# A change to a kernel

A Trainium2 kernel in raw Bass. Each change is traced through the code before it is run; then its result is given, and at the end why.

## The inputs

From the reference program:

~~~python
kernel_name = 'mk_seq_preln_d1_jaxref_r8_93ebb0'
_drawn_inputs = setup_inputs
def setup_inputs(seed: int=0):
    np.random.seed(seed)
    _w = jnp.asarray
    def _L0_attn_setup():
        import jax, jax.numpy as jnp
        import numpy as np
        from jax import lax
        N_EMBD = 128
        N_HEAD = 16
        HEAD_DIM = N_EMBD // N_HEAD
        EPS = 1e-06
        B, T = (4, 256)
        def _feature_map(x):
            return jax.nn.elu(x) + 1.0
        key = jax.random.key(seed)
        ks = jax.random.split(key, 5)
        scale = 1.0 / np.sqrt(N_EMBD)
        return {'x': jax.random.normal(ks[0], (B, T, N_EMBD), jnp.float32), 'W_attn': jax.random.normal(ks[1], (N_EMBD, 3 * N_EMBD), jnp.float32) * scale, 'b_attn': jax.random.normal(ks[2], (3 * N_EMBD,), jnp.float32) * 0.01, 'W_proj': jax.random.normal(ks[3], (N_EMBD, N_EMBD), jnp.float32) * scale, 'b_proj': jax.random.normal(ks[4], (N_EMBD,), jnp.float32) * 0.01}
    _L0_attn_in = _L0_attn_setup()
    def _L0_ffn_setup():
        import jax, jax.numpy as jnp
        import numpy as np
        B, S, D = (4, 256, 128)
        EXP = 4
        H = EXP * D
        E = 8
        TOP_K = 2
        key = jax.random.key(seed)
        ks = jax.random.split(key, 8)
        scale1 = 1.0 / np.sqrt(D)
        scale2 = 1.0 / np.sqrt(H)
        x = jax.random.normal(ks[0], (B, S, D), dtype=jnp.float32)
        W1 = jax.random.uniform(ks[1], (E, D, H), jnp.float32, -scale1, scale1)
        b1 = jax.random.uniform(ks[2], (E, H), jnp.float32, -scale1, scale1)
        W2 = jax.random.uniform(ks[3], (E, H, D), jnp.float32, -scale2, scale2)
        b2 = jax.random.uniform(ks[4], (E, D), jnp.float32, -scale2, scale2)
        Wr = jax.random.uniform(ks[5], (D, E), jnp.float32, -scale1, scale1)
        br = jax.random.uniform(ks[6], (E,), jnp.float32, -scale1, scale1)
        return {'input_emb': x, 'W1': W1, 'b1': b1, 'W2': W2, 'b2': b2, 'Wr': Wr, 'br': br}
    _L0_ffn_in = _L0_ffn_setup()
    _d = {'L0_attn_x': _L0_attn_in['x'], 'L0_attn_W_attn': _L0_attn_in['W_attn'], 'L0_attn_b_attn': _L0_attn_in['b_attn'], 'L0_attn_W_proj': _L0_attn_in['W_proj'], 'L0_attn_b_proj': _L0_attn_in['b_proj'], 'L0_ffn_W1': _L0_ffn_in['W1'], 'L0_ffn_b1': _L0_ffn_in['b1'], 'L0_ffn_W2': _L0_ffn_in['W2'], 'L0_ffn_b2': _L0_ffn_in['b2'], 'L0_ffn_Wr': _L0_ffn_in['Wr'], 'L0_ffn_br': _L0_ffn_in['br']}
    _x0 = _d['L0_attn_x']
    _d['L0_attn_x'] = jax.random.normal(jax.random.fold_in(jax.random.key(seed), 1), (16, 256, 128), dtype=_x0.dtype)
    del _x0
    return _d
def setup_inputs(seed=0):
    import zlib
    import numpy as np
    out = dict(_drawn_inputs(seed))
    spreads = {}
    factors = {'L0_attn_b_attn': 3.594, 'L0_attn_b_proj': 3.761, 'L0_ffn_b1': 3.826, 'L0_ffn_b2': 3.225}
    for name, (base, spread) in spreads.items():
        noise = np.random.default_rng([zlib.crc32(name.encode()), seed]).standard_normal(out[name].shape)
        drawn = base * np.exp(spread * noise) if base else spread * noise
        out[name] = jnp.asarray(drawn.astype(out[name].dtype))
    for name, factor in factors.items():
        out[name] = (out[name] * factor).astype(out[name].dtype)
    return out
~~~

## The kernel

This version passes the check below. Parts that the changes do not touch are left out, as marked.

~~~python
from contextlib import ExitStack
import concourse.bass as bass
from concourse import mybir
F32 = mybir.dt.float32
F16 = mybir.dt.float16
BF16 = mybir.dt.bfloat16
I32 = mybir.dt.int32
ALU = mybir.AluOpType
ACT = mybir.ActivationFunctionType
AX = mybir.AxisListType
def block_kernel(nc, x_d, wqkv_d, bqkv_d, wproj_d, bproj_d, w1_d, b1_d, w2_d, b2_d, wr_d, br_d, out_d):
    P = 128
    SEQS, T, D = x_d.shape
    NT = SEQS * T // P
    U = SEQS
    TPU = T // P
    H, DH = 16, D // 16
    E, _, HID = w1_d.shape
    HC = HID // P
    LN_EPS, DEN_EPS = 1e-5, 1e-6
    LOADS = 4
    TPL = NT // LOADS
    UPL = TPL // TPU
    assert TPU == 2 and D == P and U == 16
    NPL = DH + 1
    PLB = 3
    KVN = DH * D
    RING = 2
    X_SCALE = 2.0 ** 4
    W_TOP = 2.0 ** 9
    H_TOP = 2.0 ** 14
    B_ROWS = 96
    AHEAD = 4
    TOP = 2
    GPB = 2
    SLOTS = GPB * P
    NBLK = TOP * NT // GPB + E - 1
    REGION = NT * P
    ROW = D + 2
    YROWS = TOP * NT * P
    GROUPS = [3, 3, 3, 2, 2, 2, 1]
    NG = len(GROUPS)
    G_U0 = [sum(GROUPS[:g]) for g in range(NG)]
    G_LAST = [G_U0[g] + GROUPS[g] - 1 for g in range(NG)]
# ... lines 45 to 47 left out
    SCATTERS = 2 * NT
    W_CHUNK = 2
    XG = 4
    Y_LOADS = 8
    TPY = NT // Y_LOADS
    xv = x_d.rearrange("s (a p) d -> p (s a) d", p=P)
    ov = out_d.rearrange("s (a p) d -> p (s a) d", p=P)
    x_rows = nc.dram_tensor("x_rows", [E * REGION + SLOTS, ROW], F32).ap()
    y_rows = nc.dram_tensor("y_rows", [YROWS + NBLK * SLOTS + 1, D], F32).ap()
    b2_parts = nc.dram_tensor("b2_parts", [3, E, D], BF16).ap()
    yv = y_rows[0:YROWS, :].rearrange("(p t c) d -> p t c d", p=P, c=TOP)
    with ExitStack() as ctx:
        def sb(name, shape, dt=F32):
            return ctx.enter_context(nc.sbuf_tensor(name, shape, dt))
        def sem(name):
            return ctx.enter_context(nc.semaphore(name))
        ps = ctx.enter_context(nc.psum_tensor("ps", [P, 8, 512], F32))
# ... lines 65 to 79 left out
        bias_qk = sb("bias_qk", [B_ROWS, TPU, 2 * D], BF16)
        bias_v = sb("bias_v", [B_ROWS, TPU, D], BF16)
        bproj = sb("bproj", [P, D])
# ... lines 83 to 89 left out
        ident = sb("ident", [P, P])
        tri = sb("tri", [P, P])
        ones = sb("ones", [P, P])
# ... lines 93 to 124 left out
        picked = sb("picked", [P, NT + NG + 1, E], F16)
        prod = sb("prod", [P, TOP, max(GROUPS) * TPU, E])
        pos_f = sb("pos_f", [P, TOP, NT])
        pos_i = sb("pos_i", [P, TOP, NT], I32)
        sc = sb("sc", [P, 24])
        wm = sb("wm", [P, 2, E])
        cnt8 = sb("cnt8", [P, 2, E])
        cnt_i = sb("cnt_i", [P, E], I32)
        t8 = sb("t8", [P, 4, 2, E])
        t1 = sb("t1", [P, 16])
        diag = sb("diag", [P, 5, NBLK])
        table_i = sb("table_i", [P, 2, NBLK], I32)
        table_f = sb("table_f", [P, 3, NBLK])
# ... lines 138 to 145 left out
        def places(region):
            at = [0]
            def place(n, dt=F32):
                words = n if dt in (F32, I32) else n // 2
                at[0] += words
                assert at[0] <= region.shape[1]
                piece = region[:, at[0] - words:at[0]]
                return piece if dt == F32 else piece.bitcast(dt)
            return place
        in_xs = places(xs[0:B_ROWS].rearrange("p b t d -> p (b t d)"))
        bias_in, bias_rest = in_xs(3 * D), in_xs(3 * D)
        in_xsT = places(xsT[0:B_ROWS].rearrange("p b t -> p (b t)"))
        bias_high, bias_mid = in_xsT(3 * D, BF16), in_xsT(3 * D, BF16)
# ... lines 159 to 169 left out
        x_in = [sem(f"x_in{g}") for g in range(LOADS)]
# ... lines 171 to 173 left out
        small_in = [sem(f"small_in{g}") for g in range(7)]
        const_done = sem("const_done")
# ... lines 176 to 179 left out
        chain = sem("chain")
        bias_done = sem("bias_done")
        xb_done = sem("xb_done")
        bn_done = sem("bn_done")
        stats_done = sem("stats_done")
        rstd_done = sem("rstd_done")
        shift_done = sem("shift_done")
        norm_done = sem("norm_done")
        xT_done = sem("xT_done")
        xT_out = sem("xT_out")
        qkv_done = sem("qkv_done")
        exp_done = sem("exp_done")
        v_done = sem("v_done")
        phi_done = sem("phi_done")
        wmax_done = sem("wmax_done")
        wall_done = sem("wall_done")
        scale_done = sem("scale_done")
        wcast_done = sem("wcast_done")
        wlo_done = sem("wlo_done")
        b1T_done = sem("b1T_done")
        b1T_out = sem("b1T_out")
        b1s_done = sem("b1s_done")
# ... lines 202 to 208 left out
        y_done = sem("y_done")
# ... lines 210 to 249 left out
        mix_half = sem("mix_half")
        mix_done = sem("mix_done")
        out_done = sem("out_done")
        block = ctx.enter_context(nc.Block())
        def tiles(t, u):
            return t[:, u * TPU:(u + 1) * TPU]
        def tiles_of(g):
            return slice(G_U0[g] * TPU, (G_LAST[g] + 1) * TPU)
        def group_tiles(g):
            return GROUPS[g] * TPU
        def slots_of(g):
            first = G_U0[g] * TPU + g
            return slice(first, first + group_tiles(g) + 1)
        def turns_before(g):
            return sum(2 if n > 2 else 1 for n in GROUPS[:g])
        def scattered_by(n, c):
            return 16 * len(range(c, n, TOP))
        @block.sync
        def _(sp):
            for g in range(LOADS):
                sp.dma_start(x[:, g * TPL:(g + 1) * TPL, :], xv[:, g * TPL:(g + 1) * TPL, :]).then_inc(x_in[g], 16)
            sp.dma_start(wf[:, 0, :].rearrange("p (e h) -> p e h", e=E), w1_d.rearrange("e d h -> d e h")).then_inc(w1_in, 16)
            sp.dma_start(wf[:, 1, :].rearrange("p (e c d) -> p e c d", e=E, c=HC),
                         w2_d.rearrange("e (c p) d -> p e c d", p=P)).then_inc(w2_in, 16)
            sp.wait_ge(empty_done, 1)
            for e in range(E + 1):
                sp.dma_start(x_rows[e * REGION:e * REGION + SLOTS, :].rearrange("(p g) w -> p g w", g=GPB),
                             empty[:, :, :]).then_inc(empty_out, 16)
            sp.wait_ge(b2_done, 1)
            sp.dma_start(b2_parts.rearrange("r e d -> e r d"), b2hml[:, :, :]).then_inc(b2_in, 16)
            sp.wait_ge(b2_in, 16)
            sp.dma_start(b2p[:, :, :], b2_parts).then_inc(b2_in, 16)
            sp.wait_ge(table_done, 2)
            for c in range(TOP):
                sp.wait_ge(x_scattered[c], 16 * NT)
            regs = [sp.alloc_register(name=f"row{j}") for j in range(XG)]
            for n in range(NBLK):
                b = n % XG
                sp.load(regs[b:b + 1], table_i[0:1, 0, n:n + 1])
                row = sp.snap(regs[b], min_val=0, max_val=E * REGION)
                if n >= XG:
                    sp.wait_ge(turn_done, n - XG + 1)
                    sp.wait_ge(yid_done, n - XG + 1)
                sp.dma_start(xg_w[:, b, :], x_rows[bass.ds(row, SLOTS), :].rearrange("(p g) w -> p (g w)", g=GPB)
                             ).then_inc(loaded[b], 16)
            for b in range(XG):
                sp.wait_ge(y_scattered[b], 16 * GPB * len(range(b, NBLK, XG)))
            for g in range(Y_LOADS):
                gt = slice(g * TPY, (g + 1) * TPY)
                sp.dma_start(yg[:, gt], yv[:, gt]).then_inc(y_in[g], 16)
            for g in range(Y_LOADS):
                gt = slice(g * TPY, (g + 1) * TPY)
                sp.wait_ge(mix_done, g + 1)
                sp.dma_start(ov[:, gt, :], x[:, gt, :]).then_inc(out_done, 16)
            sp.wait_ge(out_done, 16 * Y_LOADS)
        @block.gpsimd
        def _(pool):
            nc.gpsimd.memset(ident[:], 0.0).then_inc(pchain, 1)
            nc.gpsimd.memset(ones[:], 1.0).then_inc(pchain, 1)
            nc.gpsimd.memset(neghalf[:], -0.5).then_inc(const_done, 1)
            nc.gpsimd.memset(neg1[:], -1.0).then_inc(const_done, 1)
            nc.gpsimd.memset(ones_b[:], 1.0).then_inc(const_done, 1)
            nc.gpsimd.memset(bias_qk[:], 0.0).then_inc(const_done, 1)
            nc.gpsimd.memset(bias_v[:], 0.0).then_inc(const_done, 1)
            pool.wait_ge(pchain, 2)
            nc.gpsimd.affine_select(out=ident[:], in_=ident[:], compare_op=ALU.not_equal, fill=1.0, base=0,
                                    pattern=[[-1, P]], channel_multiplier=1).then_inc(const_done, 1)
            nc.gpsimd.affine_select(out=tri[:], in_=ones[:], compare_op=ALU.is_ge, fill=0.0, base=0,
                                    pattern=[[1, P]], channel_multiplier=-1).then_inc(const_done, 1)
            def layer_norm_1(g):
                gt = slice(g * TPL, (g + 1) * TPL)
                pool.wait_ge(const_done, 7)
                pool.wait_ge(stats_done, g + 1)
                nc.gpsimd.tensor_tensor(rstd[:, 0, gt], lnt[:, 4, gt], neghalf[:, gt], ALU.pow).then_inc(rstd_done, 1)
                pool.wait_ge(rstd_done, g + 1)
                nc.gpsimd.tensor_tensor(shift[:, 0, gt], lnt[:, 3, gt], rstd[:, 0, gt], ALU.mult).then_inc(shift_done, 1)
            layer_norm_1(0)
            layer_norm_1(1)
            nc.gpsimd.memset(empty[:, :, :], 0.0).then_inc(empty_done, 1)
            nc.gpsimd.memset(ones3[:], 1.0).then_inc(late_done, 1)
            nc.gpsimd.memset(ones_h[:], 1.0).then_inc(late_done, 1)
            nc.gpsimd.memset(picked[:, 0, :], 0.0).then_inc(late_done, 1)
            nc.gpsimd.iota(ints[:, 0:E], [[1, E]], base=0, channel_multiplier=0).then_inc(late_done, 1)
            nc.gpsimd.iota(col_i[:], [[0, 1]], base=0, channel_multiplier=1).then_inc(late_done, 1)
            pool.wait_ge(late_done, 5)
            nc.gpsimd.tensor_copy(iota[:], ints[:, 0:E]).then_inc(late_done, 1)
            nc.gpsimd.tensor_copy(col[:], col_i[:]).then_inc(late_done, 1)
            nc.gpsimd.tensor_copy(ident_h[:], ident[:]).then_inc(late_done, 1)
            nc.gpsimd.affine_select(out=before_h[:], in_=ones_h[:], compare_op=ALU.is_ge, fill=0.0, base=-1,
                                    pattern=[[1, P]], channel_multiplier=-1).then_inc(late_done, 1)
            pool.wait_ge(late_done, 9)
            nc.gpsimd.tensor_scalar(iota8[:], iota[:], float(-E), None, ALU.add).then_inc(late_done, 1)
            nc.gpsimd.tensor_scalar(base_h[:, :, :], iota[0:1, :].unsqueeze(1).broadcast_to([1, max(GROUPS) * TPU, E]),
                                    float(REGION), None, ALU.mult).then_inc(late_done, 1)
            nc.gpsimd.iota(ints[:, :], [[TOP, NT]], base=0, channel_multiplier=TOP * NT).then_inc(late_done, 1)
            pool.wait_ge(late_done, 12)
            nc.gpsimd.tensor_copy(rows[:, :, D], ints[:, :]).then_inc(late_done, 1)
            nc.gpsimd.iota(slot_i[:, :, :], [[SLOTS, NBLK], [1, GPB]], base=0, channel_multiplier=GPB).then_inc(late_done, 1)
            pool.wait_ge(late_done, 14)
            nc.gpsimd.tensor_copy(slot_f[:, :], slot_i[:, 0, :]).then_inc(late_done, 1)
            nc.gpsimd.tensor_scalar(spare[:, :, :], slot_i[:, :, :], float(YROWS), None, ALU.add).then_inc(late_done, 1)
            def add_bproj(g):
                gt = slice(g * TPL, (g + 1) * TPL)
                pool.wait_ge(small_in[1], 16)
                pool.wait_ge(norm_done, (g + 1) * UPL)
                nc.gpsimd.tensor_tensor(x[:, gt], x[:, gt], bproj[:, :].unsqueeze(1).broadcast_to([P, TPL, D]),
                                        ALU.add).then_inc(xb_done, 1)
            layer_norm_1(2)
            add_bproj(0)
            layer_norm_1(3)
            for g in range(1, LOADS):
                add_bproj(g)
            def kv_products(u):
                pool.wait_ge(phi_done, u + 1)
                pool.wait_ge(v_done, u + 1)
                if u >= RING:
                    pool.wait_ge(pfx_done, (u - RING + 1) * TPU)
                for a in range(TPU):
                    t = u * TPU + a
                    k = qk[:, t, D:2 * D].rearrange("p (h i) -> p h i", i=DH)
                    vt = v[:, t, :].rearrange("p (h j) -> p j h", j=DH)
                    nc.gpsimd.tensor_tensor(kvt[:, u % RING, a].rearrange("p (j h i) -> p j h i", j=DH, i=DH),
                                            k.unsqueeze(1).broadcast_to([P, DH, H, DH]),
                                            vt.unsqueeze(3).broadcast_to([P, DH, H, DH]), ALU.mult).then_inc(kv_done, 1)
            def weights_low(n):
                e = n // 2
                pool.wait_ge(wcast_done, 2 * n + 2)
                if n % 2 == 0:
                    nc.gpsimd.tensor_tensor(w1l[:, e], wf[:, 0, e * HID:(e + 1) * HID], w1h[:, e], ALU.subtract).then_inc(wlo_done, 1)
                else:
                    ec = slice(e * HC, (e + 1) * HC)
                    nc.gpsimd.tensor_tensor(w2p[:, ec, 1], wf2[:, ec], w2p[:, ec, 0], ALU.subtract).then_inc(wlo_done, 1)
            def layer_norm_2(g):
                gt = tiles_of(g)
                pool.wait_ge(stats2_done, g + 1)
                nc.gpsimd.tensor_tensor(rstd[:, 1, gt], lnt[:, 4, gt], neghalf[:, gt], ALU.pow).then_inc(rstd2_done, 1)
                pool.wait_ge(rstd2_done, g + 1)
                nc.gpsimd.tensor_tensor(shift[:, 1, gt], lnt[:, 3, gt], rstd[:, 1, gt], ALU.mult).then_inc(shift2_done, 1)
            def scatter_x(n):
                t, c = n // TOP, n % TOP
                g = in_group[t // TPU]
                pool.wait_ge(pos_done, g + 1)
                pool.wait_ge(xl_done, t // TPU + 1)
                nc.gpsimd.indirect_dma_start(out=x_rows, out_offset=bass.IndirectOffsetOnAxis(ap=pos_i[:, c, t:t + 1], axis=0),
                                             in_=rows[:, t, :], in_offset=None).then_inc(x_scattered[c], 16)
            def scatters_at(s):
                ready = [n for n in range(SCATTERS) if G_LAST[in_group[n // TOP // TPU]] + 5 <= s]
                return len(ready)
            kv_products(0)
            kv_products(1)
            pool.wait_ge(wmax_done, 3)
            nc.gpsimd.partition_all_reduce(sc[:, 4:7], sc[:, 0:3], P, bass.bass_isa.ReduceOp.max).then_inc(wall_done, 1)
            pool.wait_ge(empty_out, 16 * (E + 1))
            sent, low = 0, 0
            for s in range(U):
                pool.wait_ge(step_done, s)
                if s + 2 < U:
                    kv_products(s + 2)
# ... lines 408 to 424 left out
            def scatter_y(n):
                pool.wait_ge(y_out, n + 1)
                pool.wait_ge(yid_done, n + 1)
                for g in range(GPB):
                    nc.gpsimd.indirect_dma_start(out=y_rows, in_=ysb[:, n % XG, g], in_offset=None,
                                                 out_offset=bass.IndirectOffsetOnAxis(ap=yid[:, n % XG, g:g + 1], axis=0)
                                                 ).then_inc(y_scattered[n % XG], 16)
# ... lines 432 to 434 left out
        def _(act):
            act.dma_start(bias_in[:, :], bqkv_d.partition_broadcast(B_ROWS)).then_inc(small_in[0], 16)
            act.dma_start(wqkv[:, :], wqkv_d).then_inc(wq_in, 16)
            act.dma_start(bproj[:, :], bproj_d.partition_broadcast(P)).then_inc(small_in[1], 16)
            act.dma_start(wproj[:, :], wproj_d).then_inc(small_in[2], 16)
            act.dma_start(wr[:, :], wr_d).then_inc(small_in[3], 16)
            act.dma_start(br[:, :], br_d.partition_broadcast(P)).then_inc(small_in[4], 16)
            act.dma_start(b1r[:, :], b1_d.rearrange("e (c p) -> (e c) p", p=P)).then_inc(small_in[5], 16)
            act.dma_start(b2r[:, :], b2_d).then_inc(small_in[6], 16)
            def norm(u):
                act.wait_ge(shift_done, u // UPL + 1)
                if u >= AHEAD:
                    act.wait_ge(xT_done, u - AHEAD + 1)
                for a in range(TPU):
                    t = u * TPU + a
                    ins = nc.scalar.activation(xn1[:, u % AHEAD, a], x[:, t], ACT.Identity, bias=shift[:, 0, t:t + 1],
                                               scale=rstd[:, 0, t:t + 1])
                ins.then_inc(norm_done, 1)
            def features(u):
                par = u % 2
                act.wait_ge(qkv_done, u + 1)
                if u >= 2:
                    act.wait_ge(phi_done, u - 1)
                nc.scalar.activation(e_s[:, par].rearrange("p t d -> p (t d)"), ps[:, 2 + par, :], ACT.Exp, bias=neg1[:, :]
                                     ).then_inc(exp_done, 1)
                nc.scalar.activation(tiles(v, u), ps[:, 4 + par, 0:T].rearrange("p (a d) -> p a d", a=TPU), ACT.Copy
                                     ).then_inc(v_done, 1)
# ... lines 462 to 471 left out
            def cast_weights(e):
                act.wait_ge(scale_done, 1)
                w1e = wf[:, 0, e * HID:(e + 1) * HID]
                ec = slice(e * HC, (e + 1) * HC)
                nc.scalar.activation(w1h[:, e], w1e, ACT.Copy, scale=sc[:, 12:13]).then_inc(wcast_done, 1)
                nc.scalar.activation(w1e, w1e, ACT.Copy, scale=sc[:, 12:13]).then_inc(wcast_done, 1)
                nc.scalar.activation(w2p[:, ec, 0], wf2[:, ec], ACT.Copy, scale=sc[:, 13:14]).then_inc(wcast_done, 1)
                nc.scalar.activation(wf2[:, ec], wf2[:, ec], ACT.Copy, scale=sc[:, 13:14]).then_inc(wcast_done, 1)
            def copy_yT(u):
                act.wait_ge(yT_done, u + 1)
                if u >= 2:
                    act.wait_ge(proj_done, u - 1)
                nc.scalar.activation(xT_s[:, u % 2, :], ps[:, 6, 0:T], ACT.Copy).then_inc(yT_out, 1)
            def copy_x2(u):
                act.wait_ge(proj_done, u + 1)
                nc.scalar.activation(tiles(x, u), ps[:, 7, 0:T].rearrange("p (a d) -> p a d", a=TPU), ACT.Copy).then_inc(x2_done, 1)
# ... lines 488 to 501 left out
            def copy_x2T(g):
                n = min(GROUPS[g], 2) * T
                act.wait_ge(x2T_done, turns_before(g) + 1)
                if g >= 1:
                    act.wait_ge(lg_done, g)
                nc.scalar.activation(xsT[:, 0:2, :].rearrange("p u t -> p (u t)")[:, 0:n], ps[:, 6, 0:n], ACT.Copy).then_inc(x2T_out, 1)
                if GROUPS[g] > 2:
                    act.wait_ge(x2T_done, turns_before(g) + 2)
                    nc.scalar.activation(xsT[:, 2, :], ps[:, 7, 0:T], ACT.Copy).then_inc(x2T_out, 1)
            def copy_logits(g):
                act.wait_ge(lg_done, g + 1)
                nc.scalar.activation(lg[:, tiles_of(g), :], ps[:, 7, 0:group_tiles(g) * E].rearrange("p (t e) -> p t e", e=E),
                                     ACT.Copy).then_inc(lg_out, 1)
# ... lines 515 to 534 left out
            def copy_turned(n):
                act.wait_ge(turn_done, n + 1)
                if n >= 2:
                    act.wait_ge(up_done, n - 1)
                nc.scalar.activation(xgT[:, n % 2].rearrange("p w n -> p (w n)"), ps[:, n % 2, :], ACT.Copy).then_inc(turn_out, 1)
            def hidden_high(n):
                act.wait_ge(pre_done, n + 1)
                if n >= 2:
                    act.wait_ge(down_done, n - 1)
                nc.scalar.activation(hh[:, n % 2], pre[:, n % 2], ACT.Relu).then_inc(hi_done, 1)
            def copy_y(n):
                act.wait_ge(down_done, n + 1)
                if n >= XG:
                    act.wait_ge(y_scattered[n % XG], 16 * GPB * ((n - XG) // XG + 1))
                nc.scalar.activation(ysb[:, n % XG], ps[:, 6 + n % 2, 0:GPB * D].rearrange("p (g d) -> p g d", g=GPB),
                                     ACT.Copy).then_inc(y_out, 1)
# ... lines 551 to 566 left out
        def _(dve):
            count = {"chain": 0}
            def link(ins):
                count["chain"] += 1
                ins.then_inc(chain, 1)
                dve.wait_ge(chain, count["chain"])
            def moments(t0, t1, sign):
                me, qe, mo, qo = (st[:, t0:t1, c] for c in (1, 2, 4, 5))
                l = [lnt[:, c, t0:t1] for c in range(7)]
                nc.vector.tensor_tensor(l[0], me, mo, ALU.add)
                link(nc.vector.tensor_tensor(l[1], me, mo, ALU.subtract))
                nc.vector.tensor_tensor(l[2], qe, qo, ALU.add)
                link(nc.vector.scalar_tensor_tensor(out=l[5], in0=l[1], scalar=0.25, in1=l[1], op0=ALU.mult, op1=ALU.mult))
                nc.vector.tensor_scalar(l[3], l[0], 0.5 * sign, None, ALU.mult)
                link(nc.vector.scalar_tensor_tensor(out=l[6], in0=l[2], scalar=1.0 / D, in1=l[5], op0=ALU.mult, op1=ALU.add))
            def variance(t0, t1, scale):
                return nc.vector.tensor_scalar(lnt[:, 4, t0:t1], lnt[:, 6, t0:t1], LN_EPS, scale, ALU.add, ALU.mult)
            dve.wait_ge(small_in[0], 16)
            link(nc.vector.tensor_scalar(bias_in[:, 0:2 * D], bias_in[:, 0:2 * D], 1.0, None, ALU.add))
            link(nc.vector.tensor_copy(bias_high[:, :], bias_in[:, :]))
            link(nc.vector.tensor_tensor(bias_rest[:, :], bias_in[:, :], bias_high[:, :], ALU.subtract))
            link(nc.vector.tensor_copy(bias_mid[:, :], bias_rest[:, :]))
            dve.wait_ge(const_done, 7)
            def bias_pieces(out, cols):
                n = cols.stop - cols.start
                twice = lambda a: a.unsqueeze(1).broadcast_to([1, TPU, n])
                nc.vector.tensor_copy(out[0:1], twice(bias_high[0:1, cols])).then_inc(bias_done, 1)
                nc.vector.tensor_copy(out[32:33], twice(bias_mid[32:33, cols])).then_inc(bias_done, 1)
                nc.vector.tensor_tensor(out[64:65], twice(bias_rest[64:65, cols]), twice(bias_mid[64:65, cols]),
                                        ALU.subtract).then_inc(bias_done, 1)
            bias_pieces(bias_qk, slice(0, 2 * D))
            bias_pieces(bias_v, slice(2 * D, 3 * D))
            def stats(t0, t1):
                for t in range(t0, t1):
                    nc.vector.bn_stats(st[:, t, :], x[:, t, :]).then_inc(bn_done, 1)
            def group_moments(g):
                dve.wait_ge(bn_done, (g + 1) * TPL)
                moments(g * TPL, (g + 1) * TPL, -1.0)
                variance(g * TPL, (g + 1) * TPL, 1.0).then_inc(stats_done, 1)
            def copy_xT(u):
                dve.wait_ge(xT_done, u + 1)
                if u >= 2:
                    dve.wait_ge(qkv_done, u - 1)
                nc.vector.tensor_copy(xT_s[:, u % 2, :], ps[:, u % 2, 0:T]).then_inc(xT_out, 1)
            def phi(u):
                par = u % 2
                dve.wait_ge(exp_done, u + 1)
                nc.vector.scalar_tensor_tensor(out=tiles(qk, u).rearrange("p a d -> p (a d)"),
                                               in0=e_s[:, par].rearrange("p t d -> p (t d)"), scalar=1.0,
                                               in1=ps[:, 2 + par, :], op0=ALU.min, op1=ALU.max).then_inc(phi_done, 1)
            def weights_max(e, w):
                nc.vector.tensor_reduce(wm[:, w, e:e + 1], wf[:, w, e * HID:(e + 1) * HID], AX.X, ALU.max,
                                        apply_absolute_value=True).then_inc(chain, 1)
                count["chain"] += 1
            for g in range(2):
                dve.wait_ge(x_in[g], 16)
                stats(g * TPL, (g + 1) * TPL)
                group_moments(g)
            copy_xT(0)
            copy_xT(1)
            for u in range(U):
                g = 2 + u // 4
                if g < LOADS and u % 4 < 2:
                    dve.wait_ge(x_in[g], 16)
                    stats(g * TPL + u % 4 * 4, g * TPL + u % 4 * 4 + 4)
                    if u % 4 == 1:
                        group_moments(g)
                if u + 2 < U:
                    copy_xT(u + 2)
                phi(u)
                if u >= 8:
                    w = (u - 8) // 4
                    dve.wait_ge((w1_in, w2_in)[w], 16)
                    for e in range((u - 8) % 4 * 2, (u - 8) % 4 * 2 + 2):
                        weights_max(e, w)
            dve.wait_ge(chain, count["chain"])
            for w in range(2):
                nc.vector.tensor_reduce(sc[:, w:w + 1], wm[:, w], AX.X, ALU.max).then_inc(wmax_done, 1)
            dve.wait_ge(b1T_out, 1)
            nc.vector.tensor_reduce(sc[:, 2:3], b1T[:, :], AX.X, ALU.max, apply_absolute_value=True).then_inc(wmax_done, 1)
            def scales():
                dve.wait_ge(wall_done, 1)
                i32 = lambda a, b: sc[:, a:b].bitcast(I32)
                EXPONENT = 0x7F800000
                link(nc.vector.tensor_scalar(sc[:, 8:10], sc[:, 4:6], 1e-18, None, ALU.max))
                link(nc.vector.tensor_scalar(i32(10, 12), i32(8, 10), EXPONENT, None, ALU.bitwise_and))
                link(nc.vector.scalar_tensor_tensor(out=sc[:, 14:15], in0=sc[:, 10:11], scalar=2.0 * D, in1=sc[:, 6:7],
                                                    op0=ALU.mult, op1=ALU.add))
                link(nc.vector.tensor_scalar(i32(15, 16), i32(14, 15), EXPONENT, None, ALU.bitwise_and))
                link(nc.vector.reciprocal(sc[:, 16:17], sc[:, 15:16]))
                link(nc.vector.reciprocal(sc[:, 9:10], sc[:, 11:12]))
                link(nc.vector.tensor_scalar(sc[:, 13:14], sc[:, 9:10], W_TOP, None, ALU.mult))
                link(nc.vector.tensor_scalar(sc[:, 17:18], sc[:, 16:17], H_TOP, None, ALU.mult))
                link(nc.vector.tensor_scalar(sc[:, 12:13], sc[:, 17:18], 1.0 / X_SCALE, None, ALU.mult))
                nc.vector.tensor_copy(sc[:, 18:19], sc[:, 12:13]).then_inc(scale_done, 1)
                link(nc.vector.tensor_tensor(sc[:, 19:20], sc[:, 17:18], sc[:, 13:14], ALU.mult))
                link(nc.vector.reciprocal(sc[:, 20:21], sc[:, 19:20]))
                dve.wait_ge(small_in[6], 16)
                link(nc.vector.tensor_scalar(b2s[:, :], b2r[:, :], sc[0:E, 19:20], None, ALU.mult))
                link(nc.vector.tensor_copy(b2hml[:, 0], b2s[:, :]))
                link(nc.vector.tensor_tensor(b2f[:, :], b2s[:, :], b2hml[:, 0], ALU.subtract))
                link(nc.vector.tensor_copy(b2hml[:, 1], b2f[:, :]))
                nc.vector.tensor_tensor(b2hml[:, 2], b2f[:, :], b2hml[:, 1], ALU.subtract).then_inc(b2_done, 1)
                dve.wait_ge(small_in[4], 16)
                link(nc.vector.tensor_scalar(br_s[:, :], br[:, :], X_SCALE, None, ALU.mult))
            def multiply(s, a):
                t = s * TPU + a
                dve.wait_ge(pfx_done, t + 1)
                if s >= 1:
                    dve.wait_ge(red_done, t - TPU + 1)
                q = qk[:, t, 0:D].unsqueeze(1).unsqueeze(1).broadcast_to([P, 3, PLB, D])
                nc.vector.tensor_tensor(m_s[:, a].rearrange("p (b j n) -> p b j n", b=3, j=PLB),
                                        ps[:, 3 * a:3 * a + 3, 0:PLB * D].rearrange("p b (j n) -> p b j n", j=PLB),
                                        q, ALU.mult).then_inc(m_done, 1)
            def reduce(s, a):
                dve.wait_ge(m_done, s * TPU + a + 1)
                nc.vector.tensor_reduce(nd[:, s % 2, a, :], m_s[:, a].rearrange("p (n i) -> p n i", i=DH), AX.X,
                                        ALU.add).then_inc(red_done, 1)
# ... lines 685 to 694 left out
            def statistics(u):
                dve.wait_ge(x2_done, u + 1)
                for a in range(TPU):
                    t = u * TPU + a
                    nc.vector.bn_stats(st[:, t, :], x[:, t, :]).then_inc(bn2_done, 1)
            def moments_2(g):
                gt = tiles_of(g)
                dve.wait_ge(bn2_done, gt.stop)
                moments(gt.start, gt.stop, -1.0)
                variance(gt.start, gt.stop, 1.0 / X_SCALE ** 2).then_inc(stats2_done, 1)
            def split_low(g):
                for u in range(G_U0[g], G_LAST[g] + 1):
                    dve.wait_ge(xh_done, u + 1)
                    nc.vector.tensor_tensor(tiles(rows_h, u)[:, :, D:2 * D], xs[:, u % 4], tiles(rows_h, u)[:, :, 0:D],
                                            ALU.subtract).then_inc(xl_done, 1)
            def choose(g):
# ... lines 711 to 715 left out
                def top(values, best, where, onehot):
                    link(nc.vector.tensor_reduce(best, values, AX.X, ALU.max))
                    link(nc.vector.tensor_tensor(scratch, values, over_e(best), ALU.is_equal))
                    link(nc.vector.tensor_tensor(r8[:, 2, 0:n, :], iota_t, scratch, ALU.mult))
                    link(nc.vector.tensor_reduce(where, r8[:, 2, 0:n, :], AX.X, ALU.min))
                    link(nc.vector.tensor_tensor(onehot, iota_t, over_e(where), ALU.is_equal))
# ... lines 722 to 729 left out
                with nc.allow_low_precision(reason="counts of at most 32 tiles, exact in fp16"):
                    nc.vector.tensor_reduce(picked[:, mine.stop, :], picked[:, mine, :].rearrange("p t e -> p e t"), AX.X,
                                            ALU.add).then_inc(picked_done, 1)
            def positions(g):
                gt = tiles_of(g)
                n = group_tiles(g)
                dve.wait_ge(rank_done, g + 1)
                rank = ps[:, 7, T:T + n * E].rearrange("p (t e) -> p t e", e=E)
                ins = nc.vector.tensor_tensor(prod[:, :, 0:n, :], hot[:, :, gt, :], rank.unsqueeze(1).broadcast_to([P, TOP, n, E]),
                                              ALU.mult)
                ins.then_inc(rank_out, 1)
                dve.wait_ge(rank_out, g + 1)
                link(nc.vector.tensor_reduce(pos_f[:, :, gt], prod[:, :, 0:n, :], AX.X, ALU.add))
                nc.vector.tensor_copy(pos_i[:, :, gt], pos_f[:, :, gt]).then_inc(pos_done, 1)
            dve.wait_ge(late_done, 16)
            for s in range(U):
                for a in range(TPU):
                    multiply(s, a)
                if s >= 1:
                    statistics(s - 1)
                reduce(s, 0)
                reduce(s, 1)
                quotient(s)
                if s == 0:
                    scales()
# ... lines 755 to 825 left out
            PER = 13
# ... lines 827 to 838 left out
            def hidden_low(n):
                dve.wait_ge(hi_done, n + 1)
                if n >= 2:
                    dve.wait_ge(down_done, n - 1)
                nc.vector.scalar_tensor_tensor(out=hl[:, n % 2], in0=pre[:, n % 2], scalar=0.0, in1=hh[:, n % 2],
                                               op0=ALU.max, op1=ALU.subtract).then_inc(lo_done, 1)
            def y_rows_of(n):
                dve.wait_ge(loaded[n % XG], 16 * (n // XG + 1))
                if n >= XG:
                    dve.wait_ge(y_scattered[n % XG], 16 * GPB * ((n - XG) // XG + 1))
                link(nc.vector.scalar_tensor_tensor(out=ytok[:, n % 2, :], in0=xg[:, n % XG, :, D + 1], scalar=table_f[:, 0, n:n + 1],
                                                    in1=xg[:, n % XG, :, D], op0=ALU.not_equal, op1=ALU.add))
                nc.vector.tensor_tensor(yid[:, n % XG, :], ytok[:, n % 2, :], aside[:, n, :], ALU.max).then_inc(yid_done, 1)
# ... lines 852 to 861 left out
            def mix(g):
                gt = slice(g * TPY, (g + 1) * TPY)
                dve.wait_ge(y_in[g], 16)
                for t in range(gt.start, gt.stop):
                    nc.vector.scalar_tensor_tensor(out=x[:, t], in0=yg[:, t, 1], scalar=r1[:, 7, t:t + 1], in1=x[:, t],
                                                   op0=ALU.mult, op1=ALU.add).then_inc(mix_half, 1)
                dve.wait_ge(mix_half, gt.stop)
                dve.wait_ge(first_done, gt.stop)
                nc.vector.tensor_tensor(x[:, gt], x[:, gt], yg[:, gt, 0], ALU.add).then_inc(mix_done, 1)
# ... lines 871 to 873 left out
        def _(pe):
            pe.wait_ge(const_done, 7)
            def turn_x(u):
                pe.wait_ge(norm_done, u + 1)
                if u >= 2:
                    pe.wait_ge(xT_out, u - 1)
                for a in range(TPU):
                    ins = nc.tensor.transpose(ps[:, u % 2, a * P:(a + 1) * P], xn1[:, u % AHEAD, a], ident[:, :])
                ins.then_inc(xT_done, 1)
# ... lines 883 to 910 left out
            def prefix(u, a):
                pe.wait_ge(kv_done, u * TPU + a + 1)
                if u >= 1:
                    pe.wait_ge(m_done, (u - 1) * TPU + a + 1)
                kv = [kvt[:, u % RING, b, :] for b in range(TPU)]
                k = [qk[:, u * TPU + b, D:2 * D] for b in range(TPU)]
                for g in range(3):
                    n = PLB * D if g < 2 else 2 * D
                    o = ps[:, 3 * a + g, 0:n]
                    cols = slice(g * PLB * D, g * PLB * D + n)
                    if a == 1:
                        nc.tensor.matmul(o, ones[:, :], kv[0][:, cols], start=True, stop=False)
                    nc.tensor.matmul(o, tri[:, :], kv[a][:, cols], start=(a == 0), stop=True)
                o = ps[:, 3 * a + 2, 2 * D:3 * D]
                if a == 1:
                    nc.tensor.matmul(o, ones[:, :], k[0], start=True, stop=False)
                nc.tensor.matmul(o, tri[:, :], k[a], start=(a == 0), stop=True).then_inc(pfx_done, 1)
            def turn_y(u):
                pe.wait_ge(y_done, u + 1)
                if u >= 1:
                    pe.wait_ge(yT_out, u)
                for a in range(TPU):
                    ins = nc.tensor.transpose(ps[:, 6, a * P:(a + 1) * P], y_s[:, u % 2, a], ident[:, :])
                ins.then_inc(yT_done, 1)
            def proj(u):
                if u >= 1:
                    pe.wait_ge(x2_done, u)
                o = ps[:, 7, 0:T]
                nc.tensor.matmul(o, ident[:, :], tiles(x, u).rearrange("p a d -> p (a d)"), start=True, stop=False)
                pe.wait_ge(yT_out, u + 1)
                for a in range(TPU):
                    ins = nc.tensor.matmul(ps[:, 7, a * P:(a + 1) * P], xT_s[:, u % 2, a * P:(a + 1) * P], wproj[:, :],
                                           start=False, stop=(a == TPU - 1))
                ins.then_inc(proj_done, 1)
            def turn_x2(g, bank, first, n, spaced):
                for i in range(n):
                    u = first + i
                    pe.wait_ge(xs_done, u + 1)
                    for a in range(TPU):
                        at = (i * TPU + a) * P
                        ins = nc.tensor.transpose(ps[:, bank, at:at + P], xs[:, u % 4, a], ident[:, :])
                ins.then_inc(x2T_done, 1)
            def ranked_by(s):
                return len([g for g in range(NG) if G_LAST[g] + 5 <= s]) if s < U else NG - 3 if s == U else NG - 2
            def turn_group(g):
                pe.wait_ge(yT_out, min(G_LAST[g] + 3, U))
                turn_x2(g, 6, G_U0[g], min(GROUPS[g], 2), 0)
                if GROUPS[g] > 2:
                    pe.wait_ge(x2_done, min(G_LAST[g] + 3, U))
                    if ranked_by(G_LAST[g] + 3):
                        pe.wait_ge(rank_out, ranked_by(G_LAST[g] + 3))
                    turn_x2(g, 7, G_U0[g] + 2, 1, 0)
# ... lines 963 to 987 left out
                ins.then_inc(rank_done, 1)
            pe.wait_ge(xT_out, U)
            pe.wait_ge(phi_done, U)
            pe.wait_ge(v_done, U)
            pe.wait_ge(b1T_out, 1)
            pe.wait_ge(small_in[2], 16)
            pe.wait_ge(xb_done, LOADS)
            prefix(0, 0)
            prefix(0, 1)
            for s in range(U):
                if s + 1 < U:
                    prefix(s + 1, 0)
                if s - 5 in ended_by:
                    ranks(ended_by[s - 5])
                if s - 3 in ended_by:
# ... lines 1003 to 1027 left out
            PER = 8
# ... lines 1029 to 1074 left out
            def load_experts(n):
                mine = regs[n // PER % 2][0:min(PER, NBLK - n)]
                pe.load(mine, table_i[0:1, 1, n:n + len(mine)])
                for j, reg in enumerate(mine):
                    experts[n + j] = reg
# ... lines 1080 to 1091 left out
_INS = ['L0_attn_x', 'L0_attn_W_attn', 'L0_attn_b_attn', 'L0_attn_W_proj', 'L0_attn_b_proj', 'L0_ffn_W1', 'L0_ffn_b1',
        'L0_ffn_W2', 'L0_ffn_b2', 'L0_ffn_Wr', 'L0_ffn_br']
def kernel(**inputs):
# ... lines 1095 to 1100 left out
    for name in _INS:
        a = _np.ascontiguousarray(inputs[name])
        arrays[f"in_{name}_dram"] = a
        args.append(nc.dram_tensor(f"in_{name}_dram", a.shape, _mybir.dt.from_np(a.dtype), kind="ExternalInput").ap())
    out = nc.dram_tensor("out_dram", inputs['L0_attn_x'].shape, F32, kind="ExternalOutput").ap()
# ... lines 1106 to 1109 left out
~~~

## The check

Each version is built for the chip and then run in the instruction-level simulator with its race detector on. The run must end, and the outputs must be finite and agree with the reference within bounds. A version can fail by a data race, a semaphore race, a deadlock, NaN or inf, wrong values, a read of memory that it has not written, or a refusal by the build. The simulator fills memory that was never written with NaN and refuses most reads of bytes that still belong to an earlier tile.

## Change 1, to the kernel above

~~~diff
--- before.py
+++ after.py
@@ -18,9 +18,9 @@
     E, _, HID = w1_d.shape
     HC = HID // P
     LN_EPS, DEN_EPS = 1e-5, 1e-6
-    LOADS = 4
-    TPL = NT // LOADS
-    UPL = TPL // TPU
+    LN_TILES = [0, 2, 8, 16, 24, 32]
+    LOADS = len(LN_TILES) - 1
+    TPB = 8
     assert TPU == 2 and D == P and U == 16
     NPL = DH + 1
     PLB = 3
@@ -128,6 +128,7 @@
         pos_i = sb("pos_i", [P, TOP, NT], I32)
         sc = sb("sc", [P, 24])
         wm = sb("wm", [P, 2, E])
+        max3 = sb("max3", [3, 4])
         cnt8 = sb("cnt8", [P, 2, E])
         cnt_i = sb("cnt_i", [P, E], I32)
         t8 = sb("t8", [P, 4, 2, E])
@@ -192,6 +193,8 @@
         v_done = sem("v_done")
         phi_done = sem("phi_done")
         wmax_done = sem("wmax_done")
+        maxT_done = sem("maxT_done")
+        max3_done = sem("max3_done")
         wall_done = sem("wall_done")
         scale_done = sem("scale_done")
         wcast_done = sem("wcast_done")
@@ -253,6 +256,7 @@
         block = ctx.enter_context(nc.Block())
         def tiles(t, u):
             return t[:, u * TPU:(u + 1) * TPU]
+        loaded_with = [g for g in range(LOADS) for _ in range(LN_TILES[g], LN_TILES[g + 1], TPU)]
         def tiles_of(g):
             return slice(G_U0[g] * TPU, (G_LAST[g] + 1) * TPU)
         def group_tiles(g):
@@ -267,7 +271,8 @@
         @block.sync
         def _(sp):
             for g in range(LOADS):
-                sp.dma_start(x[:, g * TPL:(g + 1) * TPL, :], xv[:, g * TPL:(g + 1) * TPL, :]).then_inc(x_in[g], 16)
+                gt = slice(LN_TILES[g], LN_TILES[g + 1])
+                sp.dma_start(x[:, gt, :], xv[:, gt, :]).then_inc(x_in[g], 16)
             sp.dma_start(wf[:, 0, :].rearrange("p (e h) -> p e h", e=E), w1_d.rearrange("e d h -> d e h")).then_inc(w1_in, 16)
             sp.dma_start(wf[:, 1, :].rearrange("p (e c d) -> p e c d", e=E, c=HC),
                          w2_d.rearrange("e (c p) d -> p e c d", p=P)).then_inc(w2_in, 16)
@@ -317,7 +322,7 @@
             nc.gpsimd.affine_select(out=tri[:], in_=ones[:], compare_op=ALU.is_ge, fill=0.0, base=0,
                                     pattern=[[1, P]], channel_multiplier=-1).then_inc(const_done, 1)
             def layer_norm_1(g):
-                gt = slice(g * TPL, (g + 1) * TPL)
+                gt = slice(LN_TILES[g], LN_TILES[g + 1])
                 pool.wait_ge(const_done, 7)
                 pool.wait_ge(stats_done, g + 1)
                 nc.gpsimd.tensor_tensor(rstd[:, 0, gt], lnt[:, 4, gt], neghalf[:, gt], ALU.pow).then_inc(rstd_done, 1)
@@ -325,6 +330,7 @@
                 nc.gpsimd.tensor_tensor(shift[:, 0, gt], lnt[:, 3, gt], rstd[:, 0, gt], ALU.mult).then_inc(shift_done, 1)
             layer_norm_1(0)
             layer_norm_1(1)
+            layer_norm_1(2)
             nc.gpsimd.memset(empty[:, :, :], 0.0).then_inc(empty_done, 1)
             nc.gpsimd.memset(ones3[:], 1.0).then_inc(late_done, 1)
             nc.gpsimd.memset(ones_h[:], 1.0).then_inc(late_done, 1)
@@ -349,16 +355,11 @@
             nc.gpsimd.tensor_copy(slot_f[:, :], slot_i[:, 0, :]).then_inc(late_done, 1)
             nc.gpsimd.tensor_scalar(spare[:, :, :], slot_i[:, :, :], float(YROWS), None, ALU.add).then_inc(late_done, 1)
             def add_bproj(g):
-                gt = slice(g * TPL, (g + 1) * TPL)
+                gt = slice(g * TPB, (g + 1) * TPB)
                 pool.wait_ge(small_in[1], 16)
-                pool.wait_ge(norm_done, (g + 1) * UPL)
-                nc.gpsimd.tensor_tensor(x[:, gt], x[:, gt], bproj[:, :].unsqueeze(1).broadcast_to([P, TPL, D]),
+                pool.wait_ge(norm_done, (g + 1) * TPB // TPU)
+                nc.gpsimd.tensor_tensor(x[:, gt], x[:, gt], bproj[:, :].unsqueeze(1).broadcast_to([P, TPB, D]),
                                         ALU.add).then_inc(xb_done, 1)
-            layer_norm_1(2)
-            add_bproj(0)
-            layer_norm_1(3)
-            for g in range(1, LOADS):
-                add_bproj(g)
             def kv_products(u):
                 pool.wait_ge(phi_done, u + 1)
                 pool.wait_ge(v_done, u + 1)
@@ -395,10 +396,14 @@
             def scatters_at(s):
                 ready = [n for n in range(SCATTERS) if G_LAST[in_group[n // TOP // TPU]] + 5 <= s]
                 return len(ready)
+            layer_norm_1(3)
+            add_bproj(0)
+            layer_norm_1(4)
             kv_products(0)
             kv_products(1)
-            pool.wait_ge(wmax_done, 3)
-            nc.gpsimd.partition_all_reduce(sc[:, 4:7], sc[:, 0:3], P, bass.bass_isa.ReduceOp.max).then_inc(wall_done, 1)
+            add_bproj(1)
+            add_bproj(2)
+            add_bproj(3)
             pool.wait_ge(empty_out, 16 * (E + 1))
             sent, low = 0, 0
             for s in range(U):
@@ -442,7 +447,7 @@
             act.dma_start(b1r[:, :], b1_d.rearrange("e (c p) -> (e c) p", p=P)).then_inc(small_in[5], 16)
             act.dma_start(b2r[:, :], b2_d).then_inc(small_in[6], 16)
             def norm(u):
-                act.wait_ge(shift_done, u // UPL + 1)
+                act.wait_ge(shift_done, loaded_with[u] + 1)
                 if u >= AHEAD:
                     act.wait_ge(xT_done, u - AHEAD + 1)
                 for a in range(TPU):
@@ -581,28 +586,13 @@
                 link(nc.vector.scalar_tensor_tensor(out=l[6], in0=l[2], scalar=1.0 / D, in1=l[5], op0=ALU.mult, op1=ALU.add))
             def variance(t0, t1, scale):
                 return nc.vector.tensor_scalar(lnt[:, 4, t0:t1], lnt[:, 6, t0:t1], LN_EPS, scale, ALU.add, ALU.mult)
-            dve.wait_ge(small_in[0], 16)
-            link(nc.vector.tensor_scalar(bias_in[:, 0:2 * D], bias_in[:, 0:2 * D], 1.0, None, ALU.add))
-            link(nc.vector.tensor_copy(bias_high[:, :], bias_in[:, :]))
-            link(nc.vector.tensor_tensor(bias_rest[:, :], bias_in[:, :], bias_high[:, :], ALU.subtract))
-            link(nc.vector.tensor_copy(bias_mid[:, :], bias_rest[:, :]))
-            dve.wait_ge(const_done, 7)
-            def bias_pieces(out, cols):
-                n = cols.stop - cols.start
-                twice = lambda a: a.unsqueeze(1).broadcast_to([1, TPU, n])
-                nc.vector.tensor_copy(out[0:1], twice(bias_high[0:1, cols])).then_inc(bias_done, 1)
-                nc.vector.tensor_copy(out[32:33], twice(bias_mid[32:33, cols])).then_inc(bias_done, 1)
-                nc.vector.tensor_tensor(out[64:65], twice(bias_rest[64:65, cols]), twice(bias_mid[64:65, cols]),
-                                        ALU.subtract).then_inc(bias_done, 1)
-            bias_pieces(bias_qk, slice(0, 2 * D))
-            bias_pieces(bias_v, slice(2 * D, 3 * D))
             def stats(t0, t1):
                 for t in range(t0, t1):
                     nc.vector.bn_stats(st[:, t, :], x[:, t, :]).then_inc(bn_done, 1)
             def group_moments(g):
-                dve.wait_ge(bn_done, (g + 1) * TPL)
-                moments(g * TPL, (g + 1) * TPL, -1.0)
-                variance(g * TPL, (g + 1) * TPL, 1.0).then_inc(stats_done, 1)
+                dve.wait_ge(bn_done, LN_TILES[g + 1])
+                moments(LN_TILES[g], LN_TILES[g + 1], -1.0)
+                variance(LN_TILES[g], LN_TILES[g + 1], 1.0).then_inc(stats_done, 1)
             def copy_xT(u):
                 dve.wait_ge(xT_done, u + 1)
                 if u >= 2:
@@ -620,15 +610,33 @@
                 count["chain"] += 1
             for g in range(2):
                 dve.wait_ge(x_in[g], 16)
-                stats(g * TPL, (g + 1) * TPL)
+                stats(LN_TILES[g], LN_TILES[g + 1])
                 group_moments(g)
+            dve.wait_ge(small_in[0], 16)
+            link(nc.vector.tensor_scalar(bias_in[:, 0:2 * D], bias_in[:, 0:2 * D], 1.0, None, ALU.add))
+            link(nc.vector.tensor_copy(bias_high[:, :], bias_in[:, :]))
+            link(nc.vector.tensor_tensor(bias_rest[:, :], bias_in[:, :], bias_high[:, :], ALU.subtract))
+            link(nc.vector.tensor_copy(bias_mid[:, :], bias_rest[:, :]))
+            dve.wait_ge(const_done, 7)
+            def bias_pieces(out, cols):
+                n = cols.stop - cols.start
+                twice = lambda a: a.unsqueeze(1).broadcast_to([1, TPU, n])
+                nc.vector.tensor_copy(out[0:1], twice(bias_high[0:1, cols])).then_inc(bias_done, 1)
+                nc.vector.tensor_copy(out[32:33], twice(bias_mid[32:33, cols])).then_inc(bias_done, 1)
+                nc.vector.tensor_tensor(out[64:65], twice(bias_rest[64:65, cols]), twice(bias_mid[64:65, cols]),
+                                        ALU.subtract).then_inc(bias_done, 1)
+            bias_pieces(bias_qk, slice(0, 2 * D))
+            bias_pieces(bias_v, slice(2 * D, 3 * D))
             copy_xT(0)
             copy_xT(1)
+            dve.wait_ge(x_in[2], 16)
+            stats(LN_TILES[2], LN_TILES[3])
+            group_moments(2)
             for u in range(U):
-                g = 2 + u // 4
+                g = 3 + u // 4
                 if g < LOADS and u % 4 < 2:
                     dve.wait_ge(x_in[g], 16)
-                    stats(g * TPL + u % 4 * 4, g * TPL + u % 4 * 4 + 4)
+                    stats(LN_TILES[g] + u % 4 * 4, LN_TILES[g] + u % 4 * 4 + 4)
                     if u % 4 == 1:
                         group_moments(g)
                 if u + 2 < U:
@@ -639,13 +647,15 @@
                     dve.wait_ge((w1_in, w2_in)[w], 16)
                     for e in range((u - 8) % 4 * 2, (u - 8) % 4 * 2 + 2):
                         weights_max(e, w)
-            dve.wait_ge(chain, count["chain"])
-            for w in range(2):
-                nc.vector.tensor_reduce(sc[:, w:w + 1], wm[:, w], AX.X, ALU.max).then_inc(wmax_done, 1)
             dve.wait_ge(b1T_out, 1)
             nc.vector.tensor_reduce(sc[:, 2:3], b1T[:, :], AX.X, ALU.max, apply_absolute_value=True).then_inc(wmax_done, 1)
+            dve.wait_ge(chain, count["chain"])
+            nc.vector.tensor_reduce(sc[:, 0:2], wm[:, :, :], AX.X, ALU.max).then_inc(wmax_done, 1)
+            def maxima_over_partitions():
+                dve.wait_ge(maxT_done, 1)
+                link(nc.vector.tensor_reduce(max3[:, 0:1], ps[0:3, 6, T:T + P], AX.X, ALU.max))
+                nc.vector.tensor_scalar(max3[:, 1:4], ident[0:3, 0:3], max3[:, 0:1], None, ALU.mult).then_inc(max3_done, 1)
             def scales():
-                dve.wait_ge(wall_done, 1)
                 i32 = lambda a, b: sc[:, a:b].bitcast(I32)
                 EXPONENT = 0x7F800000
                 link(nc.vector.tensor_scalar(sc[:, 8:10], sc[:, 4:6], 1e-18, None, ALU.max))
@@ -742,9 +752,13 @@
                 link(nc.vector.tensor_reduce(pos_f[:, :, gt], prod[:, :, 0:n, :], AX.X, ALU.add))
                 nc.vector.tensor_copy(pos_i[:, :, gt], pos_f[:, :, gt]).then_inc(pos_done, 1)
             dve.wait_ge(late_done, 16)
+            maxima_over_partitions()
             for s in range(U):
                 for a in range(TPU):
                     multiply(s, a)
+                    if s == 0 and a == 0:
+                        dve.wait_ge(wall_done, 1)
+                        link(nc.vector.tensor_copy(sc[:, 4:7], ps[:, 6, T + P:T + P + 3]))
                 if s >= 1:
                     statistics(s - 1)
                 reduce(s, 0)
@@ -935,6 +949,7 @@
             def proj(u):
                 if u >= 1:
                     pe.wait_ge(x2_done, u)
+                pe.wait_ge(xb_done, u * TPU // TPB + 1)
                 o = ps[:, 7, 0:T]
                 nc.tensor.matmul(o, ident[:, :], tiles(x, u).rearrange("p a d -> p (a d)"), start=True, stop=False)
                 pe.wait_ge(yT_out, u + 1)
@@ -991,8 +1006,11 @@
             pe.wait_ge(v_done, U)
             pe.wait_ge(b1T_out, 1)
             pe.wait_ge(small_in[2], 16)
-            pe.wait_ge(xb_done, LOADS)
+            pe.wait_ge(wmax_done, 2)
+            nc.tensor.transpose(ps[0:3, 6, T:T + P], sc[:, 0:3], ident[:, :]).then_inc(maxT_done, 1)
             prefix(0, 0)
+            pe.wait_ge(max3_done, 1)
+            nc.tensor.matmul(ps[:, 6, T + P:T + P + 3], ones[0:3, :], max3[:, 1:4], start=True, stop=True).then_inc(wall_done, 1)
             prefix(0, 1)
             for s in range(U):
                 if s + 1 < U:
~~~

### Trace

1. The hunks in order.
 - Constants: `LN_TILES = [0, 2, 8, 16, 24, 32]` makes `LOADS` 5. `TPL` and `UPL` go and `TPB = 8` comes.
 - A new `max3` [3, 4] in SBUF, and new semaphores `maxT_done` and `max3_done`. `x_in` grows to five.
 - `loaded_with` maps a unit to its load.
 - SP: uneven x loads.
 - Pool: `layer_norm_1` takes uneven slices, and call (2) moves before the `empty` memset. `add_bproj` keeps 8 tiles. Calls (3) and (4), `add_bproj` and `kv_products` are reordered. `partition_all_reduce` and its wait on `wmax_done` are removed.
 - ACT: `norm` waits by `loaded_with`.
 - DVE: bias work moves after two loads, moments take uneven ranges, and the third group sits after `copy_xT(1)`. The maxima use two `wmax_done` increments. `maxima_over_partitions` is added, and a copy from bank 6 to `sc[:, 4:7]` follows `multiply(0, 0)`.
 - PE: `xb_done` is waited in `proj`. A transpose and a matmul in bank 6 are added.

2. Are all tiles covered? `loaded_with` holds 1 zero, 3 ones, 4 twos, 4 threes and 4 fours, 16 entries. `norm(0)` waits `shift_done` 1, `norm(1..3)` 2, `norm(4..7)` 3, `norm(8)` 4, `norm(15)` 5. The waits of `group_moments` on `bn_done` are 2, 8, 16, 24 and 32. In the loop, u=0 takes tiles 16..19, u=1 20..23, u=4 24..27, u=5 28..31. The increments before each wait add up to exactly those values. At u=8, g is 5 and `g < LOADS` stops it.

3. Can the startup deadlock? `group_moments(2)` comes after `copy_xT(0)` and `copy_xT(1)`, which need `xT_done` 2. `turn_x(0)` and `turn_x(1)` need only `norm_done` 2, hence `shift_done` 2, which Pool produces from the first two groups. If ACT already stands at `norm(4)` waiting `shift_done` 3, the earlier norms have been issued, so DVE still passes. Pool's `layer_norm_1(2)` holds up only later Pool work. The bias block needs `small_in[0]` and `const_done` 7, and Pool gives all seven before any `layer_norm_1`. qkv is partly left out; its use of `bias_done` would need nothing that bias work itself waits on in the printed lines.

4. Later Pool calls: `layer_norm_1(3)` needs `stats_done` 4, given at DVE u=1 after `phi(0)` and `copy_xT(2)`. `copy_xT(2)` needs `norm(2)`, so `shift_done` 2 suffices. `add_bproj(0)` needs `norm_done` 4. `layer_norm_1(4)` needs DVE u=5, which has passed `copy_xT(6)`; `norm(6)` needs `shift_done` 3. `copy_xT(8)` at u=6 needs `shift_done` 4, already possible. `copy_xT(12)` at u=10 needs `shift_done` 5, whose statistics were made at u=5. `kv_products(0)` and (1) need `phi_done` and `v_done` up to 2. None of the first phase on DVE waits for `kv_done`. No cycle.

5. Is x overwritten too early? `add_bproj(g)` waits `norm_done` `(g + 1) * TPB // TPU`: 4, 8, 12, 16, the units holding its eight tiles. A finished norm implies its shift, its statistics and its load, so bn_stats has read x too. Tiles 0..7 span loads 0 and 1, and `norm(3)` waited for load 1's shift.

6. Is x read too early? PE lost `pe.wait_ge(xb_done, LOADS)`. Now `proj(u)` waits `u * TPU // TPB + 1`: 1 for u=0..3, 2 for 4..7, 3 for 8..11, 4 for 12..15. `copy_x2` rewrites tiles only after `proj_done`. `xb_done` reaches 4 before Pool's step loop. Closed by the new wait in `proj`.

7. Did the removed PE wait also order Pool constants? `ident_h` and `before_h` were behind it. `prefix(0, 0)` waits `kv_done` 1, and `kv_products(0)` follows Pool's own `late_done` 14 wait, so those tables are complete. `slot_f` and `spare` come after it; DVE waits `late_done` 16 itself.

8. `kv_products(0)` and (1) now run before all norms end. They write `kvt` slots 0 and 1 and read `qk` and `v` after their semaphores. The allocation of `kvt` is left out; the printed lines show no alias.

9. Maxima. `sc[:, 2:3]` comes from `b1T` with `wmax_done` 1. After the chain wait covers all 16 `weights_max`, `sc[:, 0:2]` comes from `wm[:, :, :]`, [P, 2, E] reduced over X to [P, 2], with `wmax_done` 2. PE waits for 2, so all three columns are written. The transpose takes [128, 3] to `ps[0:3, 6, 256:384]`, a legal fp32 output inside one bank. Is bank 6 free? Q/K uses banks 2 and 3, V 4 and 5, xT 0 and 1, all drained by `phi_done`, `v_done` and `xT_out`; the b1T turn is left out and `b1T_out` is waited.

10. DVE waits `maxT_done` 1 and reduces `ps[0:3, 6, T:T + P]` to `max3[:, 0:1]`, which `link` completes before the pointer-scalar multiply with `ident[0:3, 0:3]`. `ident` is covered by DVE's `const_done` 7. The result is diagonal. Meanwhile PE writes banks 0..2 in `prefix(0, 0)`, never bank 6. The PE then waits `max3_done` 1. `ones[0:3, :]` is [3, 128] against [3, 3], giving [128, 3] at columns 384..386 within 512. Each column sums one maximum and two zeros, so every partition gets w1, w2 and b1 maxima in order. `start=True` clears bank 6's bits, and no accumulation is open there.

11. Could DVE and PE cross? DVE: `maxima_over_partitions`, then `multiply(0, 0)` on `pfx_done` 1, then `wall_done` 1. PE: transpose, `prefix(0, 0)`, wait `max3_done`, matmul, `prefix(0, 1)`. `kv_done` 1 comes from Pool independently. Both sides advance. `max3_done` precedes anything PE has not yet supplied.

12. Is the DVE copy from bank 6 safe against the next PE write there? `turn_y(0)` writes columns 0..255 of the same bank and waits `y_done` 1. quotient is partly left out, but the call `quotient(s)` on DVE follows the linked copy, and y needs the products after it. `prefix(0, 1)` and `prefix(1, 0)` use banks 3..5 and 0..2. So this collision is excluded.

13. Does `scales()` still read good data? It lost its `wall_done` wait; `link(nc.vector.tensor_copy(sc[:, 4:7], ...))` both waited `wall_done` and completed before it. Columns 4:6 and 6:7 are written under those names. The mask to the exponent tolerates small rounding in the fp32 matmul.

14. Semaphores: `wmax_done` has only DVE increments, the two new ones have one each, and `xb_done` has one engine. Space grows by 16 bytes of data a partition. A leftover use of `TPL`, `UPL` or `LOADS` in left-out lines cannot be seen.

15. Weighing: no fault is found. The riskiest access is the shared use of bank 6 by transpose, matmul and `turn_y(0)`; it is closed by `maxT_done`, `max3_done`, `wall_done` and `pe.wait_ge(y_done, u + 1)`. The forecast is a pass, with remaining risk in unseen aliases and bank use.

Verdict before the run: it passes the check (chance of passing: 84 in 100).

### Result

The version passed the check. It also gave the right result on a Trainium2 chip.

## Why change 1 passed

A near version failed with a data race:

~~~text
PsumBankConflict: PSUM bank conflict (core 0): PE WRITE(ps) and the earlier DVE READ(ps) both use PSUM bank 6, partitions 0-31, and nothing orders them: the earlier instruction is DVE instruction #137 and engine PE is only synchronized with DVE instructions through #136.
Prior Instruction I-2384 : DVE TensorCopy wait:S[wall_done]>=1 out=[dt.float32@sc_set+4:[[24, 128], [1, 3]]] in=[dt.float32@ps_set+3456:[[4096, 128], [1, 3]]]  update:S[chain]++1
[cut]
~~~

From that version to this one:

~~~diff
--- before.py
+++ after.py
@@ -657,6 +657,4 @@
                 nc.vector.tensor_scalar(max3[:, 1:4], ident[0:3, 0:3], max3[:, 0:1], None, ALU.mult).then_inc(max3_done, 1)
             def scales():
-                dve.wait_ge(wall_done, 1)
-                link(nc.vector.tensor_copy(sc[:, 4:7], ps[:, 6, T + P:T + P + 3]))
                 i32 = lambda a, b: sc[:, a:b].bitcast(I32)
                 EXPONENT = 0x7F800000
@@ -759,4 +757,7 @@
                 for a in range(TPU):
                     multiply(s, a)
+                    if s == 0 and a == 0:
+                        dve.wait_ge(wall_done, 1)
+                        link(nc.vector.tensor_copy(sc[:, 4:7], ps[:, 6, T + P:T + P + 3]))
                 if s >= 1:
                     statistics(s - 1)
~~~

The delicate place is PSUM bank 6. PE writes the summed maxima to columns 384 to 386, and DVE must copy them out before `turn_y(0)` transposes into the same bank. PE's only printed guard there is `pe.wait_ge(y_done, u + 1)`. In the version that passed, `link(nc.vector.tensor_copy(sc[:, 4:7], ps[:, 6, T + P:T + P + 3]))` stands after `multiply(0, 0)` and before `quotient(0)`. `link` makes DVE wait for the copy, so a `y_done` that follows `quotient(0)` also covers it.

The near version made the copy inside `scales()`, called after `quotient(s)`. `y_done` could then reach 1 with the copy still pending. Its message names that copy: the offset 3456 is 6 * 512 + 384. It is DVE #137, while PE is synchronized only through #136. The PE write is not named in what is printed; likely it is `turn_y(0)`.

Columns do not matter. The Trainium skill says that a PE write and a VectorE read in one bank and quadrant at once collide even at disjoint columns, so the hazard is real on the chip.

The earlier accesses are ordered by `maxT_done`, `max3_done` and `wall_done`. The kernel before the change kept these maxima out of PSUM with `partition_all_reduce`.

The trace in hindsight. The forecast was right. Step 12 decided it: it set the DVE read of bank 6 against `turn_y(0)` and closed it by the linked copy standing before `quotient(s)`. Step 12 rests in part on the body of `quotient`, which is left out; the near version's message supports its reading. Step 9 leaves the bank of the b1T turn to left-out lines, step 8 leaves the allocation of `kvt` there, and step 14 leaves any remaining use of `TPL` or `UPL`; the pass and the right chip result speak against a fault in each. Step 13's remark on rounding under the exponent mask is a guess that the printed code does not prove, though values agreed in the check.

To carry over. When a small result is parked in a PSUM bank that a later PE write reuses, check that its read completes before the very increment that the PE write waits on. Disjoint columns of one bank give no protection.
